# A change to a kernel

A Trainium2 kernel in raw Bass. Each change is traced through the code before it is run; then its result is given, and at the end why.

## The inputs

From the reference program:

~~~python
kernel_name = 'mk_adaln_d2_jaxref_r8_f7e1dc'
~~~

The reference program's inputs, by name, type and shape:

~~~text
L0_attn_hidden_states: float32 [2, 1024, 256]
L0_attn_in_proj_w: float32 [1024, 256]
L0_attn_conv_w: float32 [512, 4]
L0_attn_conv_b: float32 [512]
L0_attn_x_proj_w: float32 [48, 512]
L0_attn_dt_proj_w: float32 [512, 16]
L0_attn_dt_proj_b: float32 [512]
L0_attn_A_log: float32 [512, 16]
L0_attn_D: float32 [512]
L0_attn_out_proj_w: float32 [256, 512]
L0_ffn_router_w: float32 [8, 256]
L0_ffn_gate_w: float32 [8, 688, 256]
L0_ffn_up_w: float32 [8, 688, 256]
L0_ffn_down_w: float32 [8, 256, 688]
L0_c: float32 [2, 256]
L0_wmod: float32 [256, 1536]
L1_attn_Wq: float32 [3, 256, 256]
L1_attn_Wk: float32 [3, 256, 256]
L1_attn_Wv: float32 [3, 256, 256]
L1_attn_fc_w: float32 [256, 256]
L1_attn_fc_b: float32 [256]
L1_ffn_norm1_w: float32 [256]
L1_ffn_norm2_w: float32 [256]
L1_ffn_wq: float32 [256, 2048]
L1_ffn_wk: float32 [256, 512]
L1_ffn_wv: float32 [256, 512]
L1_ffn_wo: float32 [2048, 256]
L1_ffn_gate_w: float32 [256, 8]
L1_ffn_w1: float32 [8, 256, 512]
L1_ffn_w3: float32 [8, 256, 512]
L1_ffn_w2: float32 [8, 512, 256]
L1_c: float32 [2, 256]
L1_wmod: float32 [256, 1536]
~~~

## The kernel

This version passes the check below. Parts that the changes do not touch are left out, as marked.

~~~python
from contextlib import ExitStack, contextmanager
import numpy as np
import concourse.bass as bass
from concourse import mybir
P = 128
F32 = mybir.dt.float32
BF16 = mybir.dt.bfloat16
F32R = mybir.dt.float32r
I32 = mybir.dt.int32
U32 = mybir.dt.uint32
ALU = mybir.AluOpType
ACT = mybir.ActivationFunctionType
AX_X = mybir.AxisListType.X
B, L, D = 2, 1024, 256
NT = B * L // P
TB = L // P
KC = D // P
EPS = 1e-5
DI, NS, DTR, DC = 512, 16, 16, 4
CD = DI // P
EXP = 8
# ... lines 22 to 25 left out
SA, CA, GA, SB, CB, GB = range(6)
class Own:
    def __init__(self, eng, sem):
        self.eng, self.sem, self.base, self.n = eng, sem, 0, 0
    def mark(self, ins):
        ins.then_inc(self.sem, 1)
# ... lines 32 to 49 left out
def flat(ap):
    return ap.rearrange("p a b -> p (a b)")
# ... lines 52 to 79 left out
def over(ap, n):
    p, d = ap.shape
    return ap.rearrange("p (a d) -> p a d", a=1).to_broadcast([p, n, d])
def modvec(mod, b, which):
    return mod[:, ds(b), ds(which * D, D)].rearrange("p a d -> p (a d)")
def modulation(nc, g, layer, c_in, wmod, first=None):
    ctx = ExitStack()
    with ctx:
        sb = lambda n, s, d=F32: ctx.enter_context(nc.sbuf_tensor(f"m{layer}_{n}", s, d))
        sem = lambda n: ctx.enter_context(nc.semaphore(f"m{layer}_{n}"))
# ... lines 90 to 92 left out
        s_own = sem("own")
# ... lines 94 to 96 left out
        mod, ps = g.mod, g.ps
        block = ctx.enter_context(nc.Block())
        @block.sync
        def _(sp):
            with nc.allow_non_contiguous_dma(reason="256 values"):
# ... lines 102 to 114 left out
        def _(act):
            act.wait_ge(s_in, (layer + 1) * LOADED)
            act.activation(sc[:, :, :], cT[:, :, :], ACT.Silu).then_inc(s_silu, 1)
            act_sqrt(act, g.nrm, g, 1)
            for b in range(B):
                act.wait_ge(s_mm, layer * B + b + 1)
                act.activation(mod[:, b, :], ps[:, 4 * b:4 * b + 3, :].rearrange("p a n -> p (a n)"),
                               ACT.Copy).then_inc(s_raw, 1)
# ... lines 123 to 149 left out
def mamba(nc, g, w_in, conv_w, conv_b, xproj, dtw, dtb, a_log, dskip, w_out):
    ctx = ExitStack()
    with ctx:
        sb = lambda n, s, d=F32: ctx.enter_context(nc.sbuf_tensor(f"mb_{n}", s, d))
        x, mod, ps, ident, nrm = g.x, g.mod, g.ps, g.ident, g.nrm
        def sem(n):
            s = ctx.enter_context(nc.semaphore(f"mb_{n}"))
            g.spent.append(s)
            return s
        st, mean, var, sd, rstd, t_unused = nrm
        BK = B * CD
        NIT = BK * NS
        bb, dg = sb("bb", [P, NS, L]), sb("dg", [P, NS, L])
        ud = sb("ud", [P, 2, 2, L])
        xz, h, dbx, hts = sb("xz", [P, 2, L]), sb("h", [P, 2, L]), sb("dbx", [P, 2, L]), sb("hts", [P, 2, L])
        cw, cb, db, dsk = sb("cw", [P, CD, DC]), sb("cb", [P, CD]), sb("db", [P, CD]), sb("dsk", [P, CD])
        am = sb("am", [P, CD, NS])
        ct = sb("ct", [P, B, TB * NS])
        xn = bb[:, 0:2, :].rearrange("p a (t d) -> p (a t) d", d=D)
# ... lines 169 to 181 stand in the diff
        tmp = h[:, 0, 0:2 * D].rearrange("p (a d) -> p a d", a=2)
        dram = lambda n, s: nc.dram_tensor(f"mb_{n}", s, F32, kind="Internal").ap()
        d_u, d_dt, d_xa, d_z, d_g = (dram(n, [BK, P, L]) for n in ("du", "ddt", "dxa", "dz", "dgat"))
        d_b, d_dg = dram("db_rows", [B, NS, L]), dram("ddiag", [NS, P, L])
        s_in, s_win, s_own, s_am, s_pad = sem("in"), sem("win"), sem("own"), sem("am"), sem("pad")
        s_xn, s_tr, s_ip, s_ev = sem("xn"), sem("tr"), sem("ip"), sem("ev")
        s_tap, s_conv, s_xa, s_z = sem("tap"), sem("conv"), sem("xa"), sem("z")
# ... lines 189 to 196 stand in the diff
        s_skip, s_gated, s_gin, s_op, s_res = sem("skip"), sem("gated"), sem("gin"), sem("op"), sem("res")
        block = ctx.enter_context(nc.Block())
        def pair(i):
            return flat(ps[:, 2 * i:2 * i + 2, :])
        @block.sync
        def _(sp):
            sp.dma_start(win, w_in.rearrange("(k p) n -> p k n", p=P)).then_inc(s_win, 16)
            loads = [(cw[:, :, :], conv_w.rearrange("(k p) n -> p k n", p=P)), (cb[:, :], conv_b), (db[:, :], dtb),
                     (dsk[:, :], dskip), (am[:, :, :], a_log.rearrange("(k p) n -> p k n", p=P)),
# ... lines 206 to 234 stand in the diff
                    sp.wait_ge(s_da, (kk - 1) * NS)
                sp.dma_start(ud[:, kk % 2, 0, :], d_u[kk]).then_inc(s_ud[kk % 2], 16)
                sp.dma_start(ud[:, kk % 2, 1, :], d_dt[kk]).then_inc(s_ud[kk % 2], 16)
            def load_xz(kk):
                if kk > 0:
                    sp.wait_ge(s_gated, kk)
                    sp.dma_start(d_g[kk - 1], xz[:, 0, :]).then_inc(s_gout, 16)
                    sp.wait_ge(s_gout, 16 * kk)
                sp.dma_start(xz[:, 0, :], d_xa[kk]).then_inc(s_xz, 16)
                sp.dma_start(xz[:, 1, :], d_z[kk]).then_inc(s_xz, 16)
            def load_rows(b, q):
                if b > 0:
                    sp.wait_ge(s_dbx, (b * CD - 1) * NS + 2 * q + 2)
                with nc.allow_non_contiguous_dma(reason="one row for all partitions"):
                    sp.dma_start(bb[:, 2 * q:2 * q + 2, :], d_b[b, 2 * q:2 * q + 2, :].rearrange(
                        "(a n) l -> a n l", a=1).to_broadcast([P, 2, L])).then_inc(s_bb[q], 16)
# ... lines 251 to 269 stand in the diff
                if kk == CD:
                    for q in range(NS // 2):
                        load_rows(1, q)
                        load_diag(1, q)
                load_xz(kk)
            last = (BK - 1) * NS
# ... lines 276 to 280 left out
            sp.wait_ge(s_gin, 16 * BK)
        @block.vector
        def _(dve):
            own = Own(dve, s_own)
            dve.memset(xp[:, :, 0:DC - 1], 0.0).then_inc(s_pad, 1)
            def normalised(b):
                if b > 0:
                    dve.wait_ge(s_tr, 4 * b)
                for j in range(TB):
                    c = b * TB + j
                    own.mark(dve.tensor_scalar(xn[:, j, :], x[:, c, :], mean[:, c:c + 1], rstd[:, c:c + 1],
                                               ALU.subtract, ALU.mult))
# ... lines 293 to 333 stand in the diff
                dve.scalar_tensor_tensor(xz[:, 0, :], xz[:, 0, :], dsk[:, kk % CD:kk % CD + 1], pair(3), ALU.mult,
                                         ALU.add).then_inc(s_skip, 1)
                dve.wait_ge(s_skip, kk + 1)
                dve.tensor_tensor(xz[:, 0, :], xz[:, 0, :], xz[:, 1, :], ALU.mult).then_inc(s_gated, 1)
            for at in range(NIT):
                kk, n = at // NS, at % NS
# ... lines 340 to 343 left out
                dve.tensor_tensor_scan(h[:, at % 2, :], pair(at % 2), dbx[:, at % 2, :], 0.0, ALU.mult, ALU.add).then_inc(s_h, 1)
                if n == 1 and kk > 0:
                    gate(kk - 1)
            gate(BK - 1)
# ... lines 348 to 355 left out
        def _(act):
            act.wait_ge(s_in, 16 * 7)
            act.activation(am[:, :, :], am[:, :, :], ACT.Exp).then_inc(s_am, 1)
            act.wait_ge(s_am, 1)
            act.activation(am[:, :, :], am[:, :, :], ACT.Copy, scale=-1.0).then_inc(s_am, 1)
            act.wait_ge(s_pad, 1)
# ... lines 362 to 420 stand in the diff
            def decay(at):
                kk, n = at // NS, at % NS
                if n == 0:
                    act.wait_ge(s_ud[kk % 2], 32 * (kk // 2 + 1))
                if at >= 2:
                    act.wait_ge(s_h, at - 1)
                act.activation(pair(at % 2), ud[:, kk % 2, 1, :], ACT.Exp, scale=am[:, kk % CD, n:n + 1]).then_inc(s_da, 1)
            decay(0)
            decay(1)
            for at in range(NIT):
                for half in range(2):
                    act.wait_ge(s_tp, 2 * at + half + 1)
                    if at >= 2:
                        act.wait_ge(s_y, at - 1)
                    act.activation(hts[:, at % 2, half * 512:(half + 1) * 512], ps[:, 4 + half, :], ACT.Copy).then_inc(s_ht, 1)
                if at + 2 < NIT:
# ... lines 437 to 461 stand in the diff
                    pool.wait_ge(s_ud[kk % 2], 32 * (kk // 2 + 1))
                if kk % CD == 0 and n % 2 == 0:
                    pool.wait_ge(s_bb[n // 2], 16 * (kk // CD + 1))
                if at >= 2:
                    pool.wait_ge(s_h, at - 1)
                pool.tensor_tensor(dbx[:, at % 2, :], ud[:, kk % 2, 0, :], bb[:, n, :], ALU.mult).then_inc(s_dbx, 1)
        @block.tensor
        def _(pe):
            def turned(b):
# ... lines 471 to 526 stand in the diff
                    if at >= 1:
                        pe.wait_ge(s_ht, 2 * (at - 1) + half + 1)
                    for q in range(4):
                        c = (4 * half + q) * P
                        tr = pe.transpose(ps[:, 4 + half, q * P:(q + 1) * P], h[:, at % 2, c:c + P], ident[:, :])
                    tr.then_inc(s_tp, 1)
            def sum_state(at):
                kk, n = at // NS, at % NS
                if n == 0 and kk > 0:
                    pe.wait_ge(s_skip, kk)
                if kk == 0 and n == 0:
                    pe.wait_ge(s_dg, NS)
                if kk == CD and n % 2 == 0:
                    pe.wait_ge(s_dgin[n // 2], 16)
                for half in range(2):
                    pe.wait_ge(s_ht, 2 * at + half + 1)
                    for q in range(4):
                        c = (4 * half + q) * P
                        mm = pe.matmul(ps[:, 6 + half, q * P:(q + 1) * P], hts[:, at % 2, c:c + P], dg[:, n, c:c + P],
                                       start=(n == 0 and q == 0), stop=(n == NS - 1), skip_group_check=True)
# ... lines 547 to 552 left out
            pe.wait_ge(s_gin, 16 * BK)
            pe.wait_ge(s_gated, BK)
# ... lines 555 to 578 left out
def spread(ap, n):
    p, d = ap.shape
    return ap.rearrange("p (d a) -> p d a", a=1).to_broadcast([p, d, n])
MOE_SEMS = ("in", "acc", "rows", "pad", "own", "nrm", "xn", "wt", "cols", "modT", "res", "tr", "xT", "lg", "lgT",
# ... lines 583 to 586 left out
def moe(nc, g, layer, F, router, gate_w, up_w, down_w, hs=None, norm_w=None, out=None):
    ctx = ExitStack()
    with ctx:
        sb = lambda n, s, d=F32: ctx.enter_context(nc.sbuf_tensor(f"e{layer}_{n}", s, d))
        sem = lambda n: g.moe_sems[n]
        x, mod, ps, ident = g.x, g.mod, g.ps, g.ident
# ... lines 593 to 595 left out
        NF = len(FCH)
        FULL = F // P
        HALF = NF // 2
        S = SLOT_TILES
        W = D + EXP
        RING = 4
        NG = NT // 4
        ROWS = B * L
# ... lines 604 to 617 left out
        xT, hT = c([2, KC * P]), c([2, NF * P])
# ... lines 619 to 650 left out
        s_own, s_nrm, s_xn, s_wt = sem("own"), sem("nrm"), sem("xn"), sem("wt")
        s_cols, s_modT, s_res = sem("cols"), sem("modT"), sem("res")
        s_tr, s_xT, s_lg, s_lgT, s_bt = sem("tr"), sem("xT"), sem("lg"), sem("lgT"), sem("bt")
# ... lines 654 to 698 left out
        def _(pool):
            if hs is not None:
                for b in range(B):
# ... lines 702 to 705 left out
                    ins = pool.tensor_tensor(x[:, v, :], x[:, v, :], res[:, v, :], ALU.add)
                ins.then_inc(s_res, 1)
# ... lines 708 to 726 left out
        def _(act):
            act_sqrt(act, nrm, g, 1)
            for r in range(NG):
# ... lines 730 to 734 left out
                for k in range(KC):
                    if hs is None:
                        q = (r // (NG // B)) * 2 * KC + k
                        ins = act.activation(xTg[:, r % 2, k, :], ps[:, 2 * (r % 2) + k, :], ACT.Identity,
                                             bias=modT[:, q + KC:q + KC + 1], scale=modT[:, q:q + 1])
                    else:
                        ins = act.activation(xTg[:, r % 2, k, :], ps[:, 2 * (r % 2) + k, :], ACT.Copy)
                ins.then_inc(s_xT, 1)
                if r >= 1:
# ... lines 744 to 746 left out
                    act.activation(lgT[:, (r - 1) % 2, :], ps[0:EXP, 4 + (r - 1) % 2, :], ACT.Copy).then_inc(s_lgT, 1)
            act.wait_ge(s_lg, NG)
            act.wait_ge(s_bt, NG - 2)
            act.activation(lgT[:, (NG - 1) % 2, :], ps[0:EXP, 4 + (NG - 1) % 2, :], ACT.Copy).then_inc(s_lgT, 1)
            act.wait_ge(s_exd, 1)
            act.activation(ex[:, :], ex[:, :], ACT.Exp).then_inc(s_ex, 1)
# ... lines 753 to 755 left out
            act.activation(v[:, 0, :, :], oht[:, :, :], ACT.Copy, scale=p1).then_inc(s_v0, 1)
            for i in range(S):
# ... lines 758 to 764 left out
                for a in range(2):
                    n = HALF if a == 0 else NF - HALF
                    ins = act.activation(hT[:, i % 2, a * HALF * P:(a * HALF + n) * P], ps[:, 4 + a, 0:n * P], ACT.Copy)
                ins.then_inc(s_hts, 1)
        @block.tensor
        def _(pe):
            if hs is None:
                for b in range(B):
                    for q, which in enumerate((CB, SB)):
                        for k in range(KC):
                            n = (b * 2 + q) * KC + k
                            tr = pe.transpose(ps[:, 6 + n // 4, (n % 4) * P:(n % 4 + 1) * P],
# ... lines 777 to 779 left out
            def turn(r):
# ... lines 781 to 783 left out
                for k in range(KC):
                    for t in range(4):
                        tr = pe.transpose(ps[:, 2 * (r % 2) + k, t * P:(t + 1) * P],
# ... lines 787 to 795 left out
            def back(r):
# ... lines 797 to 799 left out
                for t in range(4):
                    tr = pe.transpose(ps[:, 6, (4 * r + t) * EXP:(4 * r + t + 1) * EXP], lgT[:, r % 2, t * P:(t + 1) * P],
# ... lines 802 to 823 left out
            def turn_x(i):
# ... lines 825 to 827 left out
                for k in range(KC):
                    tr = pe.transpose(ps[:, 7, k * P:(k + 1) * P], xin[:, i % RING, k * P:(k + 1) * P], ident[:, :])
# ... lines 830 to 843 left out
            def turn_h(i):
# ... lines 845 to 847 left out
                for c, (f0, n) in enumerate(FCH):
                    a, col = (0, c) if c < HALF else (1, c - HALF)
                    tr = pe.transpose(ps[0:n, 4 + a, col * P:(col + 1) * P], hh[:, f0:f0 + n], ident[:, :])
# ... lines 851 to 872 left out
        def _(dve):
            own = Own(dve, s_own)
            st, mean, var, sd, rstd, t = nrm
            if hs is None:
                dve_rstd(dve, own, x, nrm, g, 1, False)
                for j in range(NT):
                    ins = dve.tensor_scalar(xn[:, j, 0:D], x[:, j, :], mean[:, j:j + 1], rstd[:, j:j + 1], ALU.subtract, ALU.mult)
# ... lines 880 to 885 left out
            else:
# ... lines 887 to 889 left out
                for j in range(NT):
                    ins = dve.scalar_tensor_tensor(xn[:, j, 0:D], hs[:, j, :], rstd[:, j:j + 1], nwb[:, :], ALU.mult, ALU.mult)
# ... lines 892 to 1007 left out
def attn1(nc, g, wq, wk, wv, fc_w, fc_b):
    ctx = ExitStack()
    with ctx:
        sb = lambda n, s, d=F32: ctx.enter_context(nc.sbuf_tensor(f"a1_{n}", s, d))
        sem = lambda n: ctx.enter_context(nc.semaphore(f"a1_{n}"))
        x, mod, ps, ident = g.x, g.mod, g.ps, g.ident
        SCALE = 1.0 / float(np.sqrt(np.float32(D)))
# ... lines 1015 to 1017 left out
        HI, LO = 0, 1
        THREE = ((HI, HI), (HI, LO), (LO, HI))
        hT = [sb("hT" + half, [P, KC, L], F32R) for half in ("hi", "lo")]
# ... lines 1021 to 1027 left out
        RING = LAG + 1
# ... lines 1029 to 1034 left out
        s_tr, s_hT, s_hl = sem("tr"), sem("hT"), sem("hl")
# ... lines 1036 to 1045 left out
        def pair(i):
            return flat(ps[:, 2 * i:2 * i + 2, :])
# ... lines 1048 to 1253 left out
def attn2(nc, g, hs, norm_w, wq, wk, wv, wo):
    ctx = ExitStack()
    with ctx:
        sb = lambda n, s, d=F32: ctx.enter_context(nc.sbuf_tensor(f"a2_{n}", s, d))
        sem = lambda n: ctx.enter_context(nc.semaphore(f"a2_{n}"))
        x, mod, ps, ident = g.x, g.mod, g.ps, g.ident
        SCALE = 1.0 / float(np.sqrt(HD))
# ... lines 1261 to 1268 left out
        HI, LO = 0, 1
        hT, wh, qT, kT, v, eT = ([
# ... lines 1271 to 1286 left out
        def pair(i, w=L, p=slice(0, P)):
            return flat(ps[p, 2 * i:2 * i + 2, :])[:, 0:w]
# ... lines 1289 to 1317 left out
        steps = sequence()
# ... lines 1319 to 1328 left out
        bank = {x: (4, 5, 7)[r % 3] for r, x in enumerate(ring)}
# ... lines 1330 to 1344 left out
        def _(dve):
# ... lines 1346 to 1360 left out
            with dve.Fori(0, B) as b, own.turn(b, B, KV * (REP * TB + TB)):
                for j in range(TB):
                    c = b * TB + j
                    ins = dve.scalar_tensor_tensor(xn[:, j, :], flat(hs[:, ds(c), :]), rstd[:, ds(c)], nwb[:, :], ALU.mult, ALU.mult)
# ... lines 1365 to 1383 left out
                def body(kv, follows):
# ... lines 1385 to 1403 left out
                    for what, i, h in steps:
# ... lines 1405 to 1430 left out
                        elif what == "out":
                            hj = flat(hs[:, ds(b * TB + i), :])
                            dve.wait_ge(s["wo"], it * TB + i + 1)
                            dve.tensor_tensor(hj, ps[:, bank[what, i, h], 0:D], hj, ALU.add).then_inc(s["hs"], 1)
# ... lines 1435 to 1468 left out
        def _(act):
            act.sem_inc(s["v"], 1)
            act_sqrt(act, nrm, g, 1)
            act_sqrt(act, nrm, g, 2)
            with act.Fori(0, B) as b:
                def high_weights(it, c):
                    at = (slice(None), slice(None), slice(c * WPIECE, (c + 1) * WPIECE))
                    act.wait_ge(s["w"], (it + 1) * 48)
                    act.activation(wh[HI][at], w_s[at], ACT.Copy).then_inc(s["whigh"], 1)
                for c in range(WPIECES):
                    high_weights(b * KV, c)
                for q in range(4):
                    act.wait_ge(s["tr"], b * 4 + q + 1)
                    act.activation(hT[HI][:, q // 2, (q % 2) * 512:(q % 2) * 512 + 512], ps[:, q, :], ACT.Copy).then_inc(s["hT"], 1)
                def high(it, i):
                    act.wait_ge(s["sum"], it * NPROJ + i + 1)
                    act.activation(qT[HI][:, i, :] if i < REP else kT[HI][:, :], r1[:, i % 2, :], ACT.Copy).then_inc(s["high"], 1)
                for i in range(NPROJ):
                    high(b * KV, i)
                def body(kv, follows):
                    it = b * KV + kv
                    act.wait_ge(s["unit"], it * UNITS + NPROJ + 1)
                    act.activation(flat(v[HI][:, :, :]), pair(NPROJ % 2), ACT.Copy).then_inc(s["v"], 1)
                    def exponentials(i, h):
# ... lines 1493 to 1497 left out
                        act.activation(e[:, i % 2, h, 0:(i + 1) * P], pair(n % 2, (i + 1) * P), ACT.Exp, bias=nb[:, q:q + 1],
                                       scale=SCALE, accum_out=sm[:, q:q + 1]).then_inc(s["e"], 1)
                    for what, i, h in act_steps:
# ... lines 1501 to 1506 left out
                        elif what == "turn":
                            k = i * (i + 1) // 2 + h
                            act.wait_ge(s["tp"], it * BLOCKS + k + 1)
                            act.activation(eT[HI][:, k % 3, :], ps[:, bank[what, i, h], :], ACT.Copy).then_inc(s["eT"], 1)
                        elif what == "value" and h == i:
# ... lines 1512 to 1514 left out
                            act.activation(ao[:, i % 2, :, :].rearrange("p a b -> p (a b)"), ps[:, 6, :], ACT.Copy).then_inc(s["ao"], 1)
                key_heads(act, b, body)
        @block.tensor
        def _(pe):
            pe.wait_ge(s["cst"], 1)
            with pe.Fori(0, B) as b:
                pe.wait_ge(s["xn"], b + 1)
                pe.wait_ge(s["hs"], 1 + b * KV * TB)
                for q in range(4):
                    for j in range(4):
                        tr = pe.transpose(ps[:, q, j * P:(j + 1) * P],
                                          xn[:, 4 * (q % 2) + j, (q // 2) * P:(q // 2 + 1) * P], ident[:, :])
                    tr.then_inc(s["tr"], 1)
# ... lines 1528 to 1540 left out
                def project_values(it):
                    pe.wait_ge(s["rot"], it * NPROJ + NPROJ - 1)
                    for j in range(TB):
                        for k in range(KC):
                            for x_, y_ in THREE:
                                mm = pe.matmul(ps[:, 2 * (NPROJ % 2) + j // 4, (j % 4) * P:(j % 4 + 1) * P],
                                               hT[x_][:, k, j * P:(j + 1) * P], wh[y_][:, k, NPROJ * HD:WC],
# ... lines 1548 to 1552 left out
                def body(kv, follows):
# ... lines 1554 to 1556 left out
                    def scores(i, h):
# ... lines 1558 to 1560 left out
                        elif i == 0 and h == 1:
# ... lines 1562 to 1584 left out
                    for what, i, j in steps:
                        if what == "score":
                            scores(i, j)
                        elif what in ("split", "weights"):
                            continue
                        elif what == "project":
                            if follows and i == NPROJ:
                                project_values(it + 1)
                            elif follows:
# ... lines 1594 to 1596 left out
                        elif what == "turn":
# ... lines 1598 to 1601 left out
                            for h in range(REP):
                                tr = pe.transpose(ps[:, bank[what, i, j], h * P:(h + 1) * P], e[:, i % 2, h, j * P:(j + 1) * P], ident[:, :])
                            tr.then_inc(s["tp"], 1)
                        elif what == "value":
# ... lines 1606 to 1614 left out
                        else:
                            pe.wait_ge(s["ao"], it * TB + i + 1)
                            ring_free(ring.index((what, i, j)))
                            for h in range(REP):
                                mm = pe.matmul(ps[:, bank[what, i, j], 0:D], ao[:, i % 2, h, :], flat(wo_s[:, ds(kv * REP + h), :]),
# ... lines 1620 to 1625 left out
def program(nc, d, out):
    g = Shared()
    ctx = ExitStack()
    with ctx:
        g.x = ctx.enter_context(nc.sbuf_tensor("x", [P, NT, D], F32))
        g.mod = ctx.enter_context(nc.sbuf_tensor("mod", [P, B, 6 * D], F32))
        g.ident = ctx.enter_context(nc.sbuf_tensor("ident", [P, P], F32))
        g.ps = ctx.enter_context(nc.psum_tensor("ps", [P, 8, 512], F32))
        g.s_var, g.s_sd = (ctx.enter_context(nc.semaphore(n)) for n in ("var", "sd"))
# ... lines 1635 to 1641 stand in the diff
        g.nrm = norm_buffers(lambda n, s: ctx.enter_context(nc.sbuf_tensor(n, s, F32)), "n")
        g.d = d
        def first(sp, s):
            sp.dma_start(g.x[:, :, :], d["hidden"].rearrange("(j p) d -> p j d", p=P)).then_inc(s, 16)
            sp.dma_start(g.ident[:, :], d["ident"]).then_inc(s, 16)
# ... lines 1647 to 1653 left out
        with hsctx:
            hs = hsctx.enter_context(nc.sbuf_tensor("hs", [P, NT, D], F32))
            attn2(nc, g, hs, d["n1"], d["wq"], d["wk"], d["wv"], d["wo"])
            moe(nc, g, 1, 512, d["router1"], d["g1"], d["u1"], d["d1"], hs, d["n2"], out)
def kernel(**inputs):
# ... lines 1659 to 1663 left out
    xp = a["L0_attn_x_proj_w"]
    pad16 = np.zeros((16, DI), np.float32)
    host = {
        "hidden": T(a["L0_attn_hidden_states"].reshape(B * L, D)),
        "ident": np.eye(P, dtype=np.float32),
        "c0": T(a["L0_c"]), "wmod0": T(a["L0_wmod"]), "c1": T(a["L1_c"]), "wmod1": T(a["L1_wmod"]),
        "w_in": T(a["L0_attn_in_proj_w"].T), "conv_w": T(a["L0_attn_conv_w"]), "conv_b": chunked(a["L0_attn_conv_b"]),
        "xproj": T(np.concatenate([xp[:DTR], pad16, xp[DTR + NS:], pad16, xp[DTR:DTR + NS]], 0).T), "dtw": T(a["L0_attn_dt_proj_w"].T),
# ... lines 1672 to 1679 left out
    ang = (k(L, dtype=np.float32)[:, None] * freq[None, :]).T
    host.update({
# ... lines 1682 to 1685 left out
        "moec": np.concatenate([
            (k(P)[:, None] < k(P)[None, :]).astype(np.float32), np.ones((P, P), np.float32),
            wide(k(P) % NT > 0), wide(k(P)), wide(k(SLOT_TILES)), wide(EXP - k(EXP)), wide(row16), wide(k(NT)),
            (k(P) + 1).astype(np.float32).reshape(P, 1), (B * L + 1 + k(P)).astype(np.float32).reshape(P, 1)], 1),
# ... lines 1690 to 1701 left out
    out = nc.dram_tensor("out_x", (B * L, D), F32, kind="ExternalOutput").ap()
    program(nc, d, out)
    r = _run(nc, [{f"in_{k}": v for k, v in host.items()}], core_ids=[0])
    return r.results[0]["out_x"].reshape(B, L, D)
~~~

## The check

Each version is built for the chip and then run in the instruction-level simulator with its race detector on. The run must end, and the outputs must be finite and agree with the reference within bounds. A version can fail by a data race, a semaphore race, a deadlock, NaN or inf, wrong values, a read of memory that it has not written, or a refusal by the build. The simulator fills memory that was never written with NaN and refuses most reads of bytes that still belong to an earlier tile. The race detector takes semaphore waits and drains, with what follows from them, as order. Queue order serves between TensorE's matmuls and transposes, except in the row-tile case below; on another engine it does not order a compute instruction's write after an earlier compute instruction's read, whatever the distance. It also counts as data races, when nothing orders them, two engines on one PSUM bank and 32-partition quadrant, reads included; two matmuls from different row tiles of one tiling mode into one bank and quadrant; and two Pool instructions in which different Q7 cores both read or both write the same 16 partitions, the cores being counted from each operand's start partition. A wait on an engine's compute instruction covers its earlier compute instructions. Most reads of SBUF or PSUM bytes last written under another tensor's name are refused, padding included.

## Change 1, to the kernel above

~~~diff
--- before.py
+++ after.py
@@ -169,13 +169,14 @@
         hT = [bb[:, 2:4, :], bb[:, 4:6, :]]
         win = bb[:, 6:8, :]
         xa = [bb[:, 8:12, :], bb[:, 12:16, :]]
-        dtv, abs_v = bb[:, 0:4, :], bb[:, 4:8, :]
+        dtv, abs_v = [bb[:, 0:4, :], bb[:, 4:8, :]], [dg[:, 12:16, :], bb[:, 8:12, :]]
+        zeros = dg[:, NS - 1, :]
         words = ud[:, :, :, :].rearrange("p a b l -> p (a b l)")
         XPW = L + DC - 1
         xp = words[:, 0:2 * XPW].rearrange("p (a l) -> p a l", a=2)
         wx = words[:, 2 * L + 64:2 * L + 64 + CD * 80].rearrange("p (k n) -> p k n", k=CD)
         wdt = words[0:DTR, 3 * L:3 * L + DI]
-        xc, zr, ur, dgr = h[:, :, :], xz[:, :, :], dbx[:, :, :], h[:, :, :]
+        xc, zr, ur = h[:, :, :], xz[:, :, :], dbx[:, :, :]
         xd = [hts[0:80, 0, :], hts[0:80, 1, :]]
         gt = [[bb[:, k, :] for k in range(CD)], [bb[:, 4 + k, :] for k in range(CD - 1)] + [xz[:, 0, :]]]
         wout = bb[:, 7, :].rearrange("p (k n) -> p k n", k=CD)
@@ -189,8 +190,8 @@
         s_dbl, s_xd, s_ctp, s_ct, s_dg = sem("dbl"), sem("xd"), sem("ctp"), sem("ct"), sem("dg")
         s_dt, s_abs, s_exp, s_log, s_sp, s_u = sem("dt"), sem("abs"), sem("exp"), sem("log"), sem("sp"), sem("u")
         s_zout, s_uout = [sem("zout0"), sem("zout1")], [sem("uout0"), sem("uout1")]
-        s_xaout, s_dtout, s_bout = sem("xaout"), [sem("dtout0"), sem("dtout1")], sem("bout")
-        s_dgout = g.dgout_sems
+        s_xaout, s_dtout, s_bout = [sem("xaout0"), sem("xaout1")], [sem("dtout0"), sem("dtout1")], sem("bout")
+        s_zero, s_zfill, s_dgout, s_relu = sem("zero"), sem("zfill"), sem("dgout"), sem("relu")
         s_ud, s_xz, s_gout = [sem("ud0"), sem("ud1")], sem("xz"), sem("gout")
         s_bb, s_dgin = [sem(f"bb{q}") for q in range(NS // 2)], [sem(f"dgin{q}") for q in range(NS // 2)]
         s_da, s_dbx, s_h, s_tp, s_ht, s_y = sem("da"), sem("dbx"), sem("h"), sem("tp"), sem("ht"), sem("y")
@@ -206,29 +207,41 @@
                      (wx, xproj.rearrange("(k p) n -> p k n", p=P)), (wdt, dtw)]
             for dst, src in loads:
                 sp.dma_start(dst, src).then_inc(s_in, 16)
+            sp.wait_ge(s_zero, 1)
+            sp.dma_start(d_dg.rearrange("n p l -> p n l"), over(zeros, NS)).then_inc(s_zfill, 16)
             def spill_z(b, k):
                 sp.wait_ge(s_z, 2 * (b * CD + k) + 2)
                 sp.dma_start(d_z[b * CD + k], zr[:, k % 2, :]).then_inc(s_zout[k % 2], 16)
             def spill_xa(b, k):
                 sp.wait_ge(s_xa, b * CD + k + 1)
-                sp.dma_start(d_xa[b * CD + k], xa[b][:, k, :]).then_inc(s_xaout, 16)
-            for k in range(CD):
-                spill_z(0, k)
+                sp.dma_start(d_xa[b * CD + k], xa[b][:, k, :]).then_inc(s_xaout[b], 16)
+            def spill_rows(b):
+                sp.wait_ge(s_xd, b + 1)
+                sp.dma_start(d_b[b], xd[b][64:80, :]).then_inc(s_bout, 16)
+            def spill_steps(b, k):
+                sp.wait_ge(s_sp, b * CD + k + 1)
+                sp.dma_start(d_dt[b * CD + k], dtv[b][:, k, :]).then_inc(s_dtout[b], 16)
+                sp.wait_ge(s_u, b * CD + k + 1)
+                sp.dma_start(d_u[b * CD + k], ur[:, k % 2, :]).then_inc(s_uout[k % 2], 16)
             for k in range(CD):
                 spill_xa(0, k)
             for k in range(CD):
-                spill_z(1, k)
+                spill_z(0, k)
+            spill_rows(0)
             for k in range(CD):
                 spill_xa(1, k)
-            for b in range(B):
-                sp.wait_ge(s_xd, b + 1)
-                sp.dma_start(d_b[b], xd[b][64:80, :]).then_inc(s_bout, 16)
-            for b in range(B):
-                for k in range(CD):
-                    sp.wait_ge(s_sp, b * CD + k + 1)
-                    sp.dma_start(d_dt[b * CD + k], dtv[:, k, :]).then_inc(s_dtout[b], 16)
-                    sp.wait_ge(s_u, b * CD + k + 1)
-                    sp.dma_start(d_u[b * CD + k], ur[:, k % 2, :]).then_inc(s_uout[k % 2], 16)
+            spill_z(1, 0)
+            for k in range(CD):
+                spill_steps(0, k)
+            for k in range(1, CD):
+                spill_z(1, k)
+            spill_rows(1)
+            flat_dg = d_dg.rearrange("n p l -> n (p l)")
+            sp.wait_ge(s_zfill, 16)
+            with nc.allow_non_contiguous_dma(reason="only the diagonals"):
+                for q in range(TB):
+                    sp.dma_start(flat_dg[:, q * P:q * P + (P - 1) * (L + 1) + 1:L + 1],
+                                 xd[1][32:48, q * P:(q + 1) * P]).then_inc(s_dgout, 16)
             def load_ud(kk):
                 if kk >= 2:
                     sp.wait_ge(s_dbx, (kk - 1) * NS)
@@ -251,19 +264,28 @@
             def load_diag(b, q):
                 sp.wait_ge(s_y, (b * CD - 1) * NS + 2 * q + 2)
                 sp.dma_start(dg[:, 2 * q:2 * q + 2, :], d_dg[2 * q:2 * q + 2].rearrange("n p l -> p n l")).then_inc(s_dgin[q], 16)
+            sp.wait_ge(s_dtout[0], 16 * CD)
             for q in range(2):
-                sp.wait_ge(s_dtout[q], 16 * CD)
+                sp.wait_ge(s_uout[q], 16 * CD // 2)
+            load_ud(0)
+            sp.wait_ge(s_bout, 16 * B)
+            load_rows(0, 0)
+            load_rows(0, 1)
+            for k in range(CD):
+                spill_steps(1, k)
+            for b in range(B):
+                sp.wait_ge(s_xaout[b], 16 * CD)
+            for q in (4, 5, 6, 7):
+                load_rows(0, q)
+            sp.wait_ge(s_dtout[1], 16 * CD)
+            for q in (2, 3):
+                load_rows(0, q)
+            for q in range(2):
                 sp.wait_ge(s_uout[q], 16 * CD)
                 sp.wait_ge(s_zout[q], 16 * CD)
-            sp.wait_ge(s_xaout, 16 * BK)
-            sp.wait_ge(s_bout, 16 * B)
-            load_ud(0)
-            for q in range(NS // 2):
-                load_rows(0, q)
             load_ud(1)
             load_xz(0)
-            for q in range(2):
-                sp.wait_ge(s_dgout[q], 16 * NS // 2)
+            sp.wait_ge(s_dgout, 16 * TB)
             for kk in range(1, BK):
                 if kk + 1 < BK:
                     load_ud(kk + 1)
@@ -293,41 +315,58 @@
                 own.wait()
                 own(dve.tensor_tensor(xn, xn, over(mod[:, b, CA * D:(CA + 1) * D], TB), ALU.mult))
                 dve.tensor_tensor(xn, xn, over(mod[:, b, SA * D:(SA + 1) * D], TB), ALU.add).then_inc(s_xn, 1)
-            def conv(b):
-                for k in range(CD):
-                    dve.wait_ge(s_tap, b * CD + k + 1)
-                    for tap in range(DC - 1):
-                        ins = dve.scalar_tensor_tensor(xc[:, k % 2, :], xp[:, k % 2, tap:tap + L], cw[:, k, tap:tap + 1],
-                                                       xc[:, k % 2, :], ALU.mult, ALU.add)
-                        if tap < DC - 2:
-                            own(ins)
-                        else:
-                            ins.then_inc(s_conv, 1)
+            def conv(b, k):
+                dve.wait_ge(s_tap, b * CD + k + 1)
+                for tap in range(DC - 1):
+                    ins = dve.scalar_tensor_tensor(xc[:, k % 2, :], xp[:, k % 2, tap:tap + L], cw[:, k, tap:tap + 1],
+                                                   xc[:, k % 2, :], ALU.mult, ALU.add)
+                    if tap < DC - 2:
+                        own(ins)
+                    else:
+                        ins.then_inc(s_conv, 1)
             def split_xd(b):
                 dve.wait_ge(s_dbl, b + 1)
-                dve.tensor_copy(xd[b], flat(ps[0:80, 2 * b:2 * b + 2, :])).then_inc(s_xd, 1)
+                dve.tensor_copy(xd[b], flat(ps[0:80, 4:6, :])).then_inc(s_xd, 1)
             def columns(b):
                 dve.wait_ge(s_ctp, b + 1)
-                dve.tensor_copy(ct[:, b, :], ps[:, 2 * b, 0:TB * NS]).then_inc(s_ct, 1)
-            def steps(b):
-                for k in range(CD):
-                    i = b * CD + k
-                    dve.wait_ge(s_log, i + 1)
-                    own(dve.tensor_tensor(dtv[:, k, :], dtv[:, k, :], abs_v[:, k, :], ALU.add))
-                    dve.sem_inc(s_sp, 1)
-                    if i >= 2:
-                        dve.wait_ge(s_uout[k % 2], 16 * (i // 2))
-                    dve.tensor_tensor(ur[:, k % 2, :], dtv[:, k, :], xa[b][:, k, :], ALU.mult).then_inc(s_u, 1)
+                dve.tensor_copy(ct[:, b, :], ps[:, 4, 0:TB * NS]).then_inc(s_ct, 1)
+            def relu(b, k):
+                dve.wait_ge(s_dt, b * CD + k + 1)
+                if b == 0 and k == 0:
+                    dve.wait_ge(s_ip, 16)
+                dve.tensor_scalar(dtv[b][:, k, :], pair(3), db[:, k:k + 1], 0.0, ALU.add, ALU.max).then_inc(s_relu, 1)
+            def steps(b, k):
+                i = b * CD + k
+                dve.wait_ge(s_log, i + 1)
+                dve.wait_ge(s_relu, i + 1)
+                own(dve.tensor_tensor(dtv[b][:, k, :], dtv[b][:, k, :], abs_v[b][:, k, :], ALU.add))
+                dve.sem_inc(s_sp, 1)
+                if i >= 2:
+                    dve.wait_ge(s_uout[k % 2], 16 * (i // 2))
+                dve.tensor_tensor(ur[:, k % 2, :], dtv[b][:, k, :], xa[b][:, k, :], ALU.mult).then_inc(s_u, 1)
             normalised(0)
             normalised(1)
-            conv(0)
-            conv(1)
+            for k in range(CD):
+                conv(0, k)
             split_xd(0)
+            conv(1, 0)
+            columns(0)
+            for k in range(CD - 1):
+                relu(0, k)
+                conv(1, k + 1)
+            relu(0, CD - 1)
             split_xd(1)
-            columns(0)
-            steps(0)
+            steps(0, 0)
+            steps(0, 1)
             columns(1)
-            steps(1)
+            relu(1, 0)
+            steps(0, 2)
+            relu(1, 1)
+            steps(0, 3)
+            relu(1, 2)
+            relu(1, 3)
+            for k in range(CD):
+                steps(1, k)
             def gate(kk):
                 dve.wait_ge(s_y, (kk + 1) * NS)
                 dve.wait_ge(s_xz, 32 * (kk + 1))
@@ -362,59 +401,73 @@
             def rows_of(b):
                 for q in range(4):
                     act.wait_ge(s_tr, 4 * b + q + 1)
-                    act.activation(hT[b][:, q // 2, (q % 2) * 512:(q % 2) * 512 + 512], ps[:, (b * 20 + q) % 8, :],
+                    act.activation(hT[b][:, q // 2, (q % 2) * 512:(q % 2) * 512 + 512], ps[:, (b * 20 + q) % 4, :],
                                    ACT.Copy).then_inc(s_ev, 1)
             def activated(b, k):
                 act.wait_ge(s_conv, b * CD + k + 1)
                 act.activation(xa[b][:, k, :], xc[:, k % 2, :], ACT.Silu).then_inc(s_xa, 1)
-            def projected(b):
-                for e in range(16):
-                    bank = (b * 20 + 4 + e) % 8
-                    act.wait_ge(s_ip, b * 16 + e + 1)
-                    c, t = e // 2, e % 2
-                    if c < CD:
-                        if t == 0 and b * CD + c >= 2:
-                            act.wait_ge(s_conv, b * CD + c - 1)
-                        act.activation(xp[:, c % 2, DC - 1 + t * 512:DC - 1 + (t + 1) * 512], ps[:, bank, :], ACT.Copy).then_inc(s_ev, 1)
-                        if t == 1:
-                            if b * CD + c >= 2:
-                                act.wait_ge(s_xa, b * CD + c - 1)
-                            act.wait_ge(s_ev, b * 20 + 4 + e + 1)
-                            act.activation(xc[:, c % 2, :], xp[:, c % 2, DC - 1:], ACT.Identity, bias=cb[:, c:c + 1],
-                                           scale=cw[:, c, DC - 1:DC]).then_inc(s_tap, 1)
-                            if c >= 1:
-                                activated(b, c - 1)
-                    else:
-                        k = c - CD
-                        if e == 2 * CD:
-                            activated(b, CD - 1)
-                        if t == 0 and b * CD + k >= 2:
-                            act.wait_ge(s_zout[k % 2], 16 * ((b * CD + k) // 2))
-                        act.activation(zr[:, k % 2, t * 512:(t + 1) * 512], ps[:, bank, :], ACT.Silu).then_inc(s_ev, 1)
-                        act.wait_ge(s_ev, b * 20 + 4 + e + 1)
-                        act.sem_inc(s_z, 1)
-            rows_of(0)
-            projected(0)
-            rows_of(1)
-            projected(1)
-            act.wait_ge(s_xd, B)
-            for b in range(B):
-                if b > 0:
-                    act.wait_ge(s_dtout[b - 1], 16 * CD)
-                for k in range(CD):
-                    act.wait_ge(s_dt, b * CD + k + 1)
-                    if b > 0:
-                        act.wait_ge(s_u, (b - 1) * CD + k + 1)
-                    act.activation(dtv[:, k, :], pair(2 + k % 2), ACT.Relu, bias=db[:, k:k + 1])
-                    if b > 0:
-                        act.wait_ge(s_sp, (b - 1) * CD + k + 1)
-                    act.activation(abs_v[:, k, :], pair(2 + k % 2), ACT.Abs, bias=db[:, k:k + 1]).then_inc(s_abs, 1)
+            def inner(b, c):
+                i = b * CD + c
+                if i >= 2:
+                    act.wait_ge(s_conv, i - 1)
+                for t in range(2):
+                    ticket = b * 20 + 4 + 2 * c + t
+                    act.wait_ge(s_ip, b * 16 + 2 * c + t + 1)
+                    act.activation(xp[:, c % 2, DC - 1 + t * 512:DC - 1 + (t + 1) * 512], ps[:, ticket % 4, :],
+                                   ACT.Copy).then_inc(s_ev, 1)
+                if i >= 2:
+                    act.wait_ge(s_xa, i - 1)
+                act.wait_ge(s_ev, ticket + 1)
+                act.activation(xc[:, c % 2, :], xp[:, c % 2, DC - 1:], ACT.Identity, bias=cb[:, c:c + 1],
+                               scale=cw[:, c, DC - 1:DC]).then_inc(s_tap, 1)
+            def gates(b, k):
+                i = b * CD + k
+                if i >= 2:
+                    act.wait_ge(s_zout[k % 2], 16 * (i // 2))
+                for t in range(2):
+                    ticket = b * 20 + 12 + 2 * k + t
+                    act.wait_ge(s_ip, b * 16 + 8 + 2 * k + t + 1)
+                    act.activation(zr[:, k % 2, t * 512:(t + 1) * 512], ps[:, ticket % 4, :], ACT.Silu).then_inc(s_ev, 1)
+                act.wait_ge(s_ev, ticket + 1)
+                act.sem_inc(s_z, 2)
+            def absolute(b, k):
+                act.wait_ge(s_dt, b * CD + k + 1)
+                if b == 0 and k == 0:
+                    act.wait_ge(s_zfill, 16)
+                if b == 1 and k == 0:
+                    act.wait_ge(s_u, CD)
+                    act.wait_ge(s_xaout[0], 16 * CD)
+                act.activation(abs_v[b][:, k, :], pair(3), ACT.Abs, bias=db[:, k:k + 1]).then_inc(s_abs, 1)
+            def log1p(b):
                 for k in range(CD):
                     act.wait_ge(s_abs, b * CD + k + 1)
-                    act.activation(abs_v[:, k, :], abs_v[:, k, :], ACT.Exp, scale=-1.0).then_inc(s_exp, 1)
+                    act.activation(abs_v[b][:, k, :], abs_v[b][:, k, :], ACT.Exp, scale=-1.0).then_inc(s_exp, 1)
                 for k in range(CD):
                     act.wait_ge(s_exp, b * CD + k + 1)
-                    act.activation(abs_v[:, k, :], abs_v[:, k, :], ACT.Ln, bias=1.0).then_inc(s_log, 1)
+                    act.activation(abs_v[b][:, k, :], abs_v[b][:, k, :], ACT.Ln, bias=1.0).then_inc(s_log, 1)
+            rows_of(0)
+            for k in range(CD):
+                inner(0, k)
+                if k > 0:
+                    activated(0, k - 1)
+            activated(0, CD - 1)
+            for k in range(CD):
+                gates(0, k)
+            rows_of(1)
+            inner(1, 0)
+            for k in range(1, CD):
+                inner(1, k)
+                activated(1, k - 1)
+                absolute(0, k - 1)
+            activated(1, CD - 1)
+            gates(1, 0)
+            absolute(0, CD - 1)
+            log1p(0)
+            for k in range(1, CD):
+                gates(1, k)
+            for k in range(CD):
+                absolute(1, k)
+            log1p(1)
             act.wait_ge(s_am, 2)
             act.wait_ge(s_ctp, B)
             act.wait_ge(s_ct, B)
@@ -437,25 +490,15 @@
                     decay(at + 2)
         @block.gpsimd
         def _(pool):
-            def diagonals(b, n, dst):
-                for q in range(TB):
-                    ins = pool.tensor_scalar(dst[:, q * P:(q + 1) * P], ident[:, :], ct[:, b, q * NS + n:q * NS + n + 1], 1.0,
-                                             ALU.mult, ALU.mult)
-                ins.then_inc(s_dg, 1)
+            pool.memset(zeros, 0.0).then_inc(s_zero, 1)
             pool.wait_ge(s_ct, 1)
             for n in range(NS):
-                diagonals(0, n, dg[:, n, :])
-            pool.wait_ge(s_ct, 2)
-            pool.wait_ge(s_xa, BK)
-            for n in range(NS):
-                if n >= 2:
-                    pool.wait_ge(s_dgout[n % 2], 16 * (n // 2))
-                diagonals(1, n, dgr[:, n % 2, :])
-                pool.wait_ge(s_dg, NS + n + 1)
-                pool.dma_start(d_dg[n], dgr[:, n % 2, :]).then_inc(s_dgout[n % 2], 16)
+                if n == 12:
+                    pool.wait_ge(s_sp, CD)
+                pool.tensor_tensor(dg[:, n, :].rearrange("p (q c) -> p q c", q=TB), over(ident[:, :], TB),
+                                   spread(ct[:, 0, n::NS], P), ALU.mult).then_inc(s_dg, 1)
             for q in range(2):
                 pool.wait_ge(s_uout[q], 16 * CD)
-                pool.wait_ge(s_dgout[q], 16 * NS // 2)
             for at in range(NIT):
                 kk, n = at // NS, at % NS
                 if n == 0:
@@ -471,56 +514,68 @@
                 pe.wait_ge(s_xn, b + 1)
                 for q in range(4):
                     ticket = b * 20 + q
-                    if ticket >= 8:
-                        pe.wait_ge(s_ev, ticket - 7)
+                    if ticket >= 4:
+                        pe.wait_ge(s_ev, ticket - 3)
                     for j in range(4):
-                        tr = pe.transpose(ps[:, ticket % 8, j * P:(j + 1) * P],
+                        tr = pe.transpose(ps[:, ticket % 4, j * P:(j + 1) * P],
                                           xn[:, 4 * (q % 2) + j, (q // 2) * P:(q // 2 + 1) * P], ident[:, :])
                     tr.then_inc(s_tr, 1)
-            def projected(b):
-                pe.wait_ge(s_win, 16)
-                pe.wait_ge(s_ev, b * 20 + 4)
-                for e in range(16):
+            def projected(b, e0, e1):
+                if e0 == 0:
+                    pe.wait_ge(s_win, 16)
+                    pe.wait_ge(s_ev, b * 20 + 4)
+                for e in range(e0, e1):
                     ticket = b * 20 + 4 + e
-                    if ticket >= 8:
-                        pe.wait_ge(s_ev, ticket - 7)
+                    pe.wait_ge(s_ev, ticket - 3)
                     c, t = e // 2, e % 2
                     for k in range(KC):
-                        mm = pe.matmul(ps[:, ticket % 8, :], win[:, k, c * P:(c + 1) * P], hT[b][:, k, t * 512:(t + 1) * 512],
+                        mm = pe.matmul(ps[:, ticket % 4, :], win[:, k, c * P:(c + 1) * P], hT[b][:, k, t * 512:(t + 1) * 512],
                                        start=(k == 0), stop=(k == KC - 1))
                     mm.then_inc(s_ip, 1)
             def narrow(b):
+                if b > 0:
+                    pe.wait_ge(s_ct, b)
                 for k in range(CD):
                     pe.wait_ge(s_xa, b * CD + k + 1)
                     for t in range(2):
-                        mm = pe.matmul(ps[0:80, 2 * b + t, :], wx[:, k, :], xa[b][:, k, t * 512:(t + 1) * 512],
+                        mm = pe.matmul(ps[0:80, 4 + t, :], wx[:, k, :], xa[b][:, k, t * 512:(t + 1) * 512],
                                        start=(k == 0), stop=(k == CD - 1))
                 mm.then_inc(s_dbl, 1)
             def columns(b):
                 pe.wait_ge(s_xd, b + 1)
                 for q in range(TB):
-                    tr = pe.transpose(ps[:, 2 * b, q * NS:(q + 1) * NS], xd[b][32:48, q * P:(q + 1) * P], ident[32:48, 32:48])
+                    tr = pe.transpose(ps[:, 4, q * NS:(q + 1) * NS], xd[b][32:48, q * P:(q + 1) * P], ident[32:48, 32:48])
                 tr.then_inc(s_ctp, 1)
-            def steps(b):
-                for k in range(CD):
-                    if b * CD + k >= 2:
-                        pe.wait_ge(s_abs, b * CD + k - 1)
-                    for t in range(2):
-                        mm = pe.matmul(ps[:, 4 + 2 * (k % 2) + t, :], wdt[:, k * P:(k + 1) * P],
-                                       xd[b][0:DTR, t * 512:(t + 1) * 512], start=True, stop=True)
-                    mm.then_inc(s_dt, 1)
+            def steps(b, k):
+                if b * CD + k >= 1:
+                    pe.wait_ge(s_abs, b * CD + k)
+                    pe.wait_ge(s_relu, b * CD + k)
+                for t in range(2):
+                    mm = pe.matmul(ps[:, 6 + t, :], wdt[:, k * P:(k + 1) * P],
+                                   xd[b][0:DTR, t * 512:(t + 1) * 512], start=True, stop=True)
+                mm.then_inc(s_dt, 1)
             turned(0)
-            projected(0)
+            projected(0, 0, 16)
             turned(1)
-            projected(1)
+            projected(1, 0, 2)
             pe.wait_ge(s_in, 16 * 7)
-            pe.wait_ge(s_ev, 40)
-            for b in range(B):
-                narrow(b)
-            for b in range(B):
-                columns(b)
-                steps(b)
+            narrow(0)
+            projected(1, 2, 4)
+            columns(0)
+            steps(0, 0)
+            for k in range(1, CD):
+                projected(1, 2 * k + 2, 2 * k + 4)
+                steps(0, k)
+            projected(1, 10, 12)
+            narrow(1)
+            projected(1, 12, 14)
+            columns(1)
+            projected(1, 14, 16)
+            for k in range(CD):
+                steps(1, k)
             pe.wait_ge(s_abs, BK)
+            pe.wait_ge(s_relu, BK)
+            pe.wait_ge(s_ct, B)
             def turn_state(at):
                 pe.wait_ge(s_h, at + 1)
                 for half in range(2):
@@ -1635,7 +1690,6 @@
         g.s_io = ctx.enter_context(nc.semaphore("io"))
         g.mod_sems = [ctx.enter_context(nc.semaphore(f"mod_{n}")) for n in ("in", "silu", "mm", "raw")]
         g.moe_sems = {n: ctx.enter_context(nc.semaphore(f"moe_{n}")) for n in MOE_SEMS}
-        g.dgout_sems = [ctx.enter_context(nc.semaphore(f"mb_dgout{q}")) for q in range(2)]
         g.pool_sems = [[ctx.enter_context(nc.semaphore(f"e{l}_{n}")) for n in ("xin0", "xin1", "xin2", "xin3", "add")] for l in range(2)]
         g.spent = list(g.moe_sems.values())
         g.norms = 0
~~~

### Trace

1. The diff, hunk by hunk.
- Views: `dtv` becomes two, bb 0:4 and bb 4:8. `abs_v` becomes dg 12:16 and bb 8:12. `zeros` is dg row 15, and `dgr` goes.
- Semaphores: `s_xaout` splits per batch, `s_zero`, `s_zfill` and `s_relu` are new, and `s_dgout` becomes one local semaphore.
- Sync, spills: a zero fill of `d_dg`, reordered spills, then eight diagonal DMAs from `xd[1][32:48]`.
- Sync, loads: `load_ud(0)` and `load_rows(0, q)` are interleaved with `spill_steps(1, k)`.
- Vector: `conv` per k, xd and ct read from banks 4 and 5, a new `relu` reading `pair(3)` (banks 6, 7), and `steps` per (b, k).
- Scalar: the ticket ring shrinks to banks 0-3, with `inner`, `gates`, `absolute` reading `pair(3)`, and `log1p`.
- Pool: a memset of `zeros`, and one `tensor_tensor` per n for the diagonals.
- Tensor: four ticket banks, narrow in banks 4 and 5, steps in banks 6 and 7, all interleaved.
- Program: `g.dgout_sems` removed.

2. Views over bb. Does `dtv[0]` overwrite live xn or hT[0]? `relu(0, 0)` waits `s_ip` 16, so `projected(0, 0, 16)` has read hT[0]. It also waits `s_dt` 1, which follows `turned(1)` on TensorE, so xn is read. `dtv[1]` covers hT[1] and win; `relu(1, 0)` waits `s_dt` 5, after `projected(1, 14, 16)`. `abs_v[1]` covers xa[0]: `absolute(1, 0)` waits `s_u` 4 and `s_xaout[0]` 64, and its `s_dt` wait follows `narrow(0)`. The memory is safe; what the `s_u` wait costs is taken up in step 7.

3. Row 15 of dg. Pool writes it and raises `s_zero`; the fill DMA reads it; `absolute(0, 0)` waits `s_zfill` 16 before writing abs_v[0]. Pool rewrites rows 12 to 15 only after `pool.wait_ge(s_sp, CD)`, which follows the four adds that read abs_v[0]. Closed.

4. Diagonals. `ct[:, 0, n::NS]` has 128/16 = 8 columns, and spread gives [128, 8, 128], which matches `over(ident, TB)` and the output view. All three are SBUF, legal for Pool. For the second batch, DRAM element q·128 + p·1025 is row p, column q·128 + p; the slice names 128 elements for each of 16 n, matching `xd[1][32:48, ...]`. The fill is waited for with `s_zfill` 16 first. Closed.

5. Ticket ring. Ticket t uses bank t % 4 and waits `s_ev` t - 3. Ticket 4 waits for 1, but `projected` already waited for `b * 20 + 4`. Ticket 38 waits for 35 and ticket 39 for 36, both supplied by `gates(1, 1)` (tickets 34 and 35). Banks 0-3 are disjoint from 4-7. In banks 4 and 5, `narrow(1)` waits `s_ct` 1, after `columns(0)` on VectorE. Closed.

6. Banks 6 and 7. The old code took both reads of the steps result on ScalarE. Now VectorE reads it with `dve.tensor_scalar(dtv[b][:, k, :], pair(3), ...)` and ScalarE with `act.activation(abs_v[b][:, k, :], pair(3), ACT.Abs, ...)`. Is there an order between the two reads for (0, 0)?
- `relu(0, 0)` waits `s_dt` 1 and `s_ip` 16. Before it on VectorE stand conv(0, 0..3), split_xd(0), conv(1, 0) and columns(0).
- `absolute(0, 0)` waits `s_dt` 1 and `s_zfill` 16. Before it on ScalarE stand inner(1, 0), inner(1, 1) and activated(1, 0), whose latest VectorE wait is `s_conv` 5, that is conv(1, 0). That comes before relu(0, 0), so it does not cover relu(0, 0).
- In the other direction, relu(0, 0) waits for nothing ScalarE does after absolute(0, 0). `s_relu` is waited for on TensorE and in the VectorE `steps`, never in the printed ScalarE code; `s_abs` is waited for on TensorE and in `log1p`.
The two reads of banks 6 and 7, all quadrants, are therefore unordered. The middle trip (0, 1) is the same: activated(1, 1) waits `s_conv` 6, conv(1, 1), which precedes relu(0, 1). The Trainium skill's PSUM page states that ScalarE and VectorE reading one bank and quadrant together is a collision, reads against reads included, and the check counts it as a race.

7. Does the interleaving for batch 1 make progress? VectorE runs relu(1, 0), steps(0, 2), relu(1, 1), steps(0, 3).
- `relu(1, 1)` waits `s_dt` 6, from TensorE `steps(1, 1)`.
- `steps(1, 1)` waits `s_abs` 5, which only `absolute(1, 0)` raises.
- `absolute(1, 0)` waits `s_u` 4, which only VectorE `steps(0, 3)` raises, behind relu(1, 1). At that point `s_u` is 3.
This is a closed cycle. ScalarE in fact stops sooner: `gates(1, 3)` waits `s_zout[1]` 48, needing `spill_z(1, 1)`, which on sync stands behind `spill_steps(0, 3)` and its `s_sp` 4. That too needs steps(0, 3). A hang is certain if the run gets there.

8. Remaining places. `s_uout` reaches 32 each before the first `load_ud(0)`, since batch 1's spills are issued later on sync. load_rows 4 to 7 wait for both xa spills, and rows 0 to 3 wait on the batch 0 dt and u spills. `dtv[1]` is spilled before rows 4 to 7 are overwritten through `s_dtout[1]` 64 only for q = 2, 3 (bb 4:8), which is the matching range. Rows q = 4, 5 write bb 8:12, which is abs_v[1]; the preceding `spill_steps(1, k)` waits `s_sp` 8, after its last read. Closed.

9. Weighing. Two faults stand. The unordered reads of `pair(3)` occur at relu(0, 0) and absolute(0, 0), during batch 0, and no wait orders them on any schedule. The cycle of step 7 is reached only in batch 1, after log1p(0). The run should meet the PSUM bank conflict first, so the forecast is a data race, with the deadlock behind it.

Verdict before the run: it fails with a data race (chance of passing: 2 in 100).

### Result

The version failed with a data race.

~~~text
PsumBankConflict: PSUM bank conflict (core 0): DVE READ(ps) and the earlier Activation READ(ps) both use PSUM bank 6, partitions 0-31, and nothing orders them: the earlier instruction is Activation instruction #46 and engine DVE is only synchronized with Activation instructions through #41.
Prior Instruction I-1263 : ACT Activation wait:S[mb_zfill]>=16 out=[dt.float32@mb_dg_set+12288:[[16384, 128], [1, 1024]]] in=[dt.float32@ps_set+3072:[[4096, 128], [1, 1024]], dt.float32@mb_db_set:[[4, 128], [1, 1]], 1, 0] func=ActivationFunctionType.Abs  update:S[mb_abs]++1
Current Instruction I-438 : DVE TensorScalarPtr wait:S[mb_ip]>=16 out=[dt.float32@mb_bb_set:[[16384, 128], [1, 1024]]] in=[dt.float32@ps_set+3072:[[4096, 128], [1, 1024]], dt.float32@mb_db_set:[[4, 128], [1, 1]], 0] op0=AluOpType.add reverse0=False op1=AluOpType.max reverse1=False apply_transpose=False is_tensor_scalar_addr=False is_scalar_tensor_tensor=False is_tensor_tensor_scan=False negate_second_output=False  update:S[mb_relu]++1
~~~

## Trying a fix

Step 6 found it: DVE TensorScalarPtr I-438 is `relu(0, 0)`, Activation I-1263 `absolute(0, 0)`, both reading bank 6; DVE's knowledge reaches #41, not #46. `absolute` must await `s_relu`. Step 7's cycle needs `steps(0, 3)` earlier, and ScalarE's `hts` writes must await the diagonal DMAs reading `xd[1]`.

~~~diff
--- before.py
+++ after.py
@@ -362,6 +362,6 @@
             relu(1, 0)
             steps(0, 2)
+            steps(0, 3)
             relu(1, 1)
-            steps(0, 3)
             relu(1, 2)
             relu(1, 3)
@@ -432,4 +432,5 @@
                 act.sem_inc(s_z, 2)
             def absolute(b, k):
+                act.wait_ge(s_relu, b * CD + k + 1)
                 act.wait_ge(s_dt, b * CD + k + 1)
                 if b == 0 and k == 0:
@@ -471,4 +472,5 @@
             act.wait_ge(s_am, 2)
             act.wait_ge(s_ctp, B)
+            act.wait_ge(s_dgout, 16 * TB)
             act.wait_ge(s_ct, B)
             def decay(at):
~~~

Each `absolute` now follows its `relu`, and the next `relu` follows `s_abs` through TensorE. With `steps(0, 3)` ahead of `relu(1, 1)`, both `s_u` 4 and `spill_z(1, 1)` are reachable. The `s_dgout` total of 128 is issued before anything that needs ScalarE's main loop. The new wait could close a cycle, but the recounted queues show none. An order resting on left-out lines is the remaining risk. Chance of passing: 82 in 100.

The patched version passed the check.

The pass bears out the conflict's cure and that the patched order runs to its end; no hunk was tested alone, nor on a chip. "ScalarE's `hts` writes must await the diagonal DMAs" is false: Pool's `s_uout` waits cover later full-width DMAs of that queue, whose writes follow those reads ring by ring. ScalarE's wait on `s_dgout` therefore adds unneeded order.

## Why change 1 failed

The deciding rule is in the check and in the Trainium skill's PSUM page: two engines on one bank and quadrant collide, reads against reads included. In the earlier kernel both reads were ScalarE's own, so no wait was needed.

On trn2, colliding readers mostly get wrong data and the run ends with status 1004. Both reads wait for the same matmul and for nothing of each other, so they can overlap on a chip, and the data would then likely be wrong (not run).

The trace in hindsight. Step 6 decided it: the last VectorE wait before `absolute(0, 0)` is `s_conv` 5, which precedes `relu(0, 0)`, and no wait runs the other way.

Step 7's cycle recounts correctly. The failing run stopped before it could show this hang. The patched version does not have it: `steps(0, 3)` now stands before `relu(1, 1)` and waits only for `s_log` 4, `s_relu` 4 and `s_uout[1]` 16, all supplied by batch 0 work. So `s_u` reaches 4 and `absolute(1, 0)` can run.

Steps 6 and 7 rest on printed lines. That `s_sp` is raised only after its add has finished, which steps 3 and 8 use, rests on the left-out part of `Own`.

To carry over. When two reads of one PSUM bank and quadrant come to stand on different engines, check that one is ordered after the other, directly or through other engines, since a shared wait on the matmul does not order them. Then trace the added waits through each engine's program order for a cycle.
